# A change to a kernel

A Trainium2 kernel in raw Bass. Each change is traced through the code before it is run; then its result is given, and at the end why.

## The inputs

From the reference program:

~~~python
kernel_name = 'mk_cond_seq_d2_seqx_r8_93f5f1'
~~~

The reference program's inputs, by name, type and shape:

~~~text
x: float32 [32, 128, 128]
cond_2048: float32 [32, 256]
mask_BxS_ik0: int32 [32, 128]
mask_BxSx1_fk1: float32 [32, 128, 1]
L0_cond_norm_scale: float32 [128]
L0_cond_norm_bias: float32 [128]
L0_cond_Wq: float32 [128, 128]
L0_cond_bq: float32 [128]
L0_cond_Wk: float32 [128, 128]
L0_cond_bk: float32 [128]
L0_cond_Wv: float32 [128, 128]
L0_cond_bv: float32 [128]
L0_cond_film_emb_W: float32 [256, 256]
L0_cond_film_emb_b: float32 [256]
L0_cond_film_norm_scale: float32 [128]
L0_cond_film_norm_bias: float32 [128]
L0_cond_film_out_W: float32 [128, 128]
L0_cond_film_out_b: float32 [128]
L1_cond_ln_w: float32 [128]
L1_cond_ln_b: float32 [128]
L1_cond_Wq: float32 [128, 128]
L1_cond_bq: float32 [128]
L1_cond_Wk: float32 [128, 128]
L1_cond_bk: float32 [128]
L1_cond_Wv: float32 [128, 128]
L1_cond_bv: float32 [128]
L1_cond_W_emb: float32 [256, 256]
L1_cond_b_emb: float32 [256]
L1_cond_ln2_w: float32 [128]
L1_cond_ln2_b: float32 [128]
L1_cond_W_out: float32 [128, 128]
L1_cond_b_out: float32 [128]
~~~

## The kernel

This version passes the check below. Parts that the changes do not touch are left out, as marked.

~~~python
from contextlib import ExitStack
import concourse.bass as bass
from concourse import mybir
F32 = mybir.dt.float32
F16 = mybir.dt.float16
BF16 = mybir.dt.bfloat16
I32 = mybir.dt.int32
ALU = mybir.AluOpType
ACT = mybir.ActivationFunctionType
AX = mybir.AxisListType
NSEQ, T, D, E = 32, 128, 128, 256
HEADS = (16, 8)
G = 4
SPL = NSEQ // G
NSTEP = 2 * SPL
EPS = 1e-5
Q, K, V, O = range(4)
NV = 10
V_G1, V_B1, V_BS, V_BT, V_G2, V_B2 = range(4, NV)
def cond_attention(nc, x, cond, mask0, mask1, vectors, weights, emb_w, out):
    ctx = ExitStack()
    with ctx:
        def sb(name, shape, dt=F32):
            return ctx.enter_context(nc.sbuf_tensor(name, shape, dt))
        def two(name, shape, dt=F32):
            return [sb(f"{name}{p}", shape, dt) for p in (0, 1)]
        def sem(name):
            return ctx.enter_context(nc.semaphore(name))
        ident = sb("ident", [128, 128])
# ... lines 30 to 40 left out
        w_emb = sb("w_emb", [128, 2, 2, 256])
# ... lines 42 to 72 left out
        xs = sb("xs", [128, NSTEP * G, 128])
        x_now = two("x_now", [128, G, 128])
        x_sums = two("x_sums", [128, G, 6])
        x_stat = two("x_stat", [128, G, 2])
        x_adj = two("x_adj", [128, 2, G])
# ... lines 78 to 82 left out
        q_nmax_t = two("q_nmax_t", [64, 128], F16)
        eq_t = two("eq_t", [128, 512])
# ... lines 85 to 88 left out
        ekn_t = two("ekn_t", [128, 512])
        ek = two("ek", [128, 512])
        v_sb = two("v_sb", [128, 512])
        attn = [two(f"attn{l}_", [128, G, 128 + HEADS[l]]) for l in (0, 1)]
        q_rsum = two("q_rsum", [128, G, 16])
        y_sb = two("y_sb", [128, 512])
        y_sums = two("y_sums", [128, G, 6])
        y_stat = two("y_stat", [128, G, 2])
        y_adj = two("y_adj", [128, 2, G])
        y_rstd = two("y_rstd", [128, G])
        yn = two("yn", [128, G, 128])
        u_t = two("u_t", [128, 512])
        tanh_t = two("tanh_t", [128, 512])
        h_t = two("h_t", [128, 512])
        bank = [ctx.enter_context(nc.psum_tensor(f"bank{b}", [128, 512], F32)) for b in range(8)]
        b_xt, b_q, b_k, b_v, b_kv, b_y0, b_y1, b_out = bank
        b_y = (b_y0, b_y1)
        x_copied = [sem(f"x_copied{i}") for i in (0, 1)]
        x_in = [sem(f"x_in{i}") for i in range(4)]
        x_now_in = [sem(f"x_now_in{i}") for i in (0, 1)]
        w_in = [sem(f"w_in{l}") for l in (0, 1)]
        vec_in, emb_in, cond_in, mask_in, brow_in, mrow_in = (
            sem(n) for n in ("vec_in", "emb_in", "cond_in", "mask_in", "brow_in", "mrow_in"))
        setup = ("ones ident shapes0 shapes1 pool_link mask_parts mask_ones ones16 "
                 "cond_half cols cond_tanh cond_silu cond_cols film valid0 valid_cols dve_link "
                 "cols_ps valid_ps cond_ps film_ps")
        R = {n: sem("r_" + n) for n in setup.split()}
        RL = {n: [sem(f"r_{n}{l}") for l in (0, 1)]
              for n in "w_gain w_hi w_lo shift bias_ps bias_hi biases".split()}
        names = ("xsums xstat xadj xrstd xnorm xt xh xl qm qmax qmaxt qmaxT qc eq k kmax kexp krsum ekn ekt ek "
                 "v vs kv at y qrsum ynorm ysums ystat yadj yrstd z zt u th h out res dout")
        S = {n: sem("s_" + n) for n in names.split()}
        def wait(eng, name, value):
            if isinstance(value, int) and value <= 0:
                return
            eng.wait_ge(S[name], value)
        def wait_apart(eng, *pairs):
            on_register = [(name, eng.lower_val(value)) for name, value in pairs
                           if not isinstance(value, int)]
            for name, value in pairs:
                if isinstance(value, int):
                    wait(eng, name, value)
            if on_register:
                eng.wait_ge(R["ones"], 1)
            for name, value in on_register:
                eng.wait_ge(S[name], value)
        def bodies(eng, body, extra):
            def single(t, extra=None):
                body(t, t // 2, t % 2, *[(s // SPL if 0 <= s < NSTEP else None) for s in (t + 1, t, t - 1, t - 2, t - 3)],
                     extra=extra or (lambda point: None))
            def loop(first, end, layer):
                with eng.Fori(0, (end - first) // 2) as pair:
                    for j in (0, 1):
                        body(pair * 2 + (first + j), pair + first // 2, j, *[layer] * 5)
            single(0, extra)
            for t in range(1, 4):
                single(t)
            loop(4, SPL, 0)
            for t in range(SPL, NSTEP + 3):
                single(t)
        def cols(t, n):
            return bass.ds(t * n, n)
        def one(i):
            return slice(i * 128, (i + 1) * 128)
        def flat(ap):
            return ap.rearrange("p b d -> p (b d)")
        def by_seq(ap):
            return ap.rearrange("p (b d) -> p b d", b=G)
        block = ctx.enter_context(nc.Block())
        @block.sync
        def _(sp):
            def load_x(dst, g, n, s):
                sp.dma_start(dst, x[g * G:(g + n) * G].rearrange("b t d -> t b d")).then_inc(s, 16)
            load_x(x_now[0][:, :, :], 0, 1, x_now_in[0])
            sp.dma_start(w_raw[:, 0], weights[:, 0]).then_inc(w_in[0], 16)
            sp.dma_start(bias_row[0:1], vectors[:, 0:4, :].rearrange("l v d -> l (v d)").unsqueeze(0)
                         ).then_inc(brow_in, 16)
            load_x(x_now[1][:, :, :], 1, 1, x_now_in[1])
            sp.dma_start(cond_sb[:, :], cond).then_inc(cond_in, 16)
            sp.wait_ge(R["mask_ones"], 1)
            for j in (0, 1):
                sp.dma_start(mask_rows[j:j + 1, :], ones_rows[:, j, :]).then_inc(mrow_in, 16)
            sp.wait_ge(R["mask_parts"], 1)
            for l in (0, 1):
                for j in (0, 1):
                    sp.dma_start(mask_rows[2 + j:3 + j, l * NSEQ * T:(l + 1) * NSEQ * T], mparts[:, 2 * l + j, :]
                                 ).then_inc(mrow_in, 16)
            sp.dma_start(w_raw[:, 1], weights[:, 1]).then_inc(w_in[1], 16)
            load_x(xs[:, 2 * G:3 * G, :], 2, 1, x_in[2])
            sp.dma_start(w_emb[:, :, :, :], emb_w).then_inc(emb_in, 16)
            for i in (0, 1):
                load_x(xs[:, i * G:(i + 1) * G, :], i, 1, x_in[i])
            load_x(xs[:, 3 * G:NSEQ, :], 3, SPL - 3, x_in[3])
            def copy(s, p, *written):
                wait_apart(sp, ("xsums", s - 1), ("xnorm", s - 1), *written)
                sp.dma_start(x_now[p][:, :, :], xs[:, cols(s, G), :]).then_inc(x_copied[p], 16)
            for i in (2, 3):
                sp.wait_ge(x_in[i], 16)
                copy(i, i % 2)
            with sp.Fori(0, SPL // 2 - 2) as pair:
                for j in (0, 1):
                    copy(pair * 2 + (4 + j), j)
            with sp.Fori(0, SPL // 2) as pair:
                for j in (0, 1):
                    copy(pair * 2 + (SPL + j), j, ("res", pair * 2 + (1 + j)))
            with sp.Fori(0, SPL // 2) as pair:
                for j in (0, 1):
                    wait_apart(sp, ("res", pair * 2 + (SPL + 1 + j)))
                    sp.dma_start(out[bass.ds((pair * 2 + j) * G, G)].rearrange("b t d -> t b d"),
                                 xs[:, cols(pair * 2 + (SPL + j), G), :]).then_inc(S["dout"], 16)
            sp.wait_ge(S["dout"], 16 * SPL)
        @block.gpsimd
        def _(pool):
            made = [0]
            def step(ins):
                made[0] += 1
                ins.then_inc(R["pool_link"], 1)
                pool.wait_ge(R["pool_link"], made[0])
            nc.gpsimd.memset(ones[:], 1.0).then_inc(R["ones"], 1)
            pool.wait_ge(R["ones"], 1)
            nc.gpsimd.memset(neg_half[:], -0.5)
            step(nc.gpsimd.affine_select(out=ident[:], in_=ones[:, 0:128], pattern=[[-1, 128]], base=0,
                                         channel_multiplier=1, compare_op=ALU.is_equal, fill=0.0))
            nc.gpsimd.tensor_copy(ident16[:], ident[:]).then_inc(R["ident"], 1)
            def shapes(l):
                h, dh = HEADS[l], 128 // HEADS[l]
                step(nc.gpsimd.affine_select(out=head_of[l][:], in_=ones[:, 0:h], pattern=[[-dh, h]], base=0,
                                             channel_multiplier=1, compare_op=ALU.is_ge, fill=0.0))
                step(nc.gpsimd.affine_select(out=head_of[l][:], in_=head_of[l][:], pattern=[[dh, h]], base=dh - 1,
                                             channel_multiplier=-1, compare_op=ALU.is_ge, fill=0.0))
                step(nc.gpsimd.affine_select(out=spread[l][:], in_=ones[0:G * h, :], pattern=[[1, 512]], base=0,
                                             channel_multiplier=-dh, compare_op=ALU.is_ge, fill=0.0))
                step(nc.gpsimd.affine_select(out=spread[l][:], in_=spread[l][:], pattern=[[-1, 512]], base=dh - 1,
                                             channel_multiplier=dh, compare_op=ALU.is_ge, fill=0.0))
                step(nc.gpsimd.tensor_copy(same_head[l][:, :].rearrange("c (h e) -> c h e", h=h),
                                           head_of[l][:, :].unsqueeze(2).broadcast_to([128, h, dh])))
                step(nc.gpsimd.tensor_copy(attn[l][0][:, :, 128:128 + h],
                                           head_of[l][:, :].unsqueeze(1).broadcast_to([128, G, h])))
                nc.gpsimd.tensor_copy(attn[l][1][:, :, 128:128 + h],
                                      head_of[l][:, :].unsqueeze(1).broadcast_to([128, G, h])
                                      ).then_inc(R[f"shapes{l}"], 1)
            def rstd(name, adj, rstd_, s):
                wait(pool, name + "adj", s + 1)
                nc.gpsimd.tensor_tensor(rstd_[:, :], adj[:, 1, :], neg_half[:, :], ALU.pow).then_inc(
                    S[name + "rstd"], 1)
            def norm(name, src, adj, rstd_, dst, s, done, *free):
                wait_apart(pool, (name + "rstd", s + 1), *free)
                for i in range(G):
                    last = nc.gpsimd.tensor_scalar(dst[:, i, :], src[:, i, :], adj[:, 0, i:i + 1], rstd_[:, i:i + 1],
                                                   ALU.add, ALU.mult)
                last.then_inc(S[done], 1)
            rstd("x", x_adj[0], x_rstd[0], 0)
            norm("x", x_now[0], x_adj[0], x_rstd[0], xn[0], 0, "xnorm")
            shapes(0)
            def body(t, m, p, n, a, b, c, d, extra=lambda point: None):
                q = 1 - p
                if n is not None:
                    rstd("x", x_adj[q], x_rstd[q], t + 1)
                    norm("x", x_now[q], x_adj[q], x_rstd[q], xn[q], t + 1, "xnorm", ("xt", t))
                if c is not None:
                    rstd("y", y_adj[p], y_rstd[p], t - 2)
                    norm("y", by_seq(y_sb[p][:, :]), y_adj[p], y_rstd[p], yn[p], t - 2, "z",
                         ("zt", t - 3))
                if a is not None:
                    wait_apart(pool, ("krsum", t + 1), ("ekt", t - 1))
                    for i in range(G):
                        last = nc.gpsimd.tensor_scalar(ekn_t[p][:, one(i)], ek_t[p][:, one(i)],
                                                       k_rsum[p][:, i:i + 1], 1.0, ALU.mult, ALU.mult)
                    last.then_inc(S["ekn"], 1)
                extra(0)
            bodies(pool, body, lambda point: shapes(1))
        @block.vector
        def _(dve):
            made = [0]
            def step(ins):
                made[0] += 1
                ins.then_inc(R["dve_link"], 1)
                dve.wait_ge(R["dve_link"], made[0])
            def sums_of(name, src, sums, which=range(G)):
                for i in which:
                    last = nc.vector.bn_stats(sums[:, i, :], src(i))
                if i == G - 1:
                    last.then_inc(S[name + "sums"], 1)
            def stats_of(name, sums, stat, s):
                wait_apart(dve, (name + "sums", s + 1))
                for i in range(G):
                    last = nc.vector.bn_aggr(stat[:, i, :], sums[:, i, :])
                last.then_inc(S[name + "stat"], 1)
            def vec(l, v):
                return vec_cols[:, l * NV + v:l * NV + v + 1]
            def weights_of(l):
                dve.wait_ge(R["ones"], 1)
                dve.wait_ge(w_in[l], 16)
                nc.vector.tensor_scalar(w_gain[:, l], w_raw[:, l, 0:3], vec(l, V_G1), 1.0, ALU.mult,
                                        ALU.mult).then_inc(RL["w_gain"][l], 1)
                nc.vector.tensor_scalar(shift_rep[:, l, :], ones[:, 0:4], vec(l, V_B1), 1.0, ALU.mult,
                                        ALU.mult).then_inc(RL["shift"][l], 1)
            def low_parts(l):
                dve.wait_ge(RL["w_hi"][l], 1)
                nc.vector.tensor_tensor(w_lo[:, l], w_gain[:, l], w_hi[:, l], ALU.subtract).then_inc(RL["w_lo"][l], 1)
            def biases_of(l, ps, ps_bq):
                dve.wait_ge(RL["bias_ps"][l], 1)
                step(nc.vector.tensor_copy(bias_hi[:, l], ps[0:4, :]))
                step(nc.vector.tensor_scalar(bias_part[:, l], bias_hi[:, l], plus_minus[:, 0:1], 1.0, ALU.mult,
                                             ALU.mult))
                step(nc.vector.scalar_tensor_tensor(out=bias2[:, l].rearrange("r n d -> r (n d)"), in0=ps[0:4, :],
                                                    scalar=ident[0:4, 1:2], in1=bias_part[:, l], op0=ALU.mult,
                                                    op1=ALU.add))
                nc.vector.tensor_scalar(k_rows[:, l], bias2[:, l, K], ones_34[:, 0:1], 1.0, ALU.add, ALU.mult)
                nc.vector.tensor_tensor(bq_col[:, l:l + 1], ps_bq, vec(l, Q), ALU.add).then_inc(RL["biases"][l], 1)
# ... lines 299 to 301 left out
            dve.wait_ge(R["cols_ps"], 1)
            nc.vector.tensor_copy(vec_cols[:, :], b_xt[:, 0:2 * NV]).then_inc(R["cols"], 1)
            dve.wait_ge(R["cols"], 1)
            weights_of(0)
            def first_stats(s):
                dve.wait_ge(x_now_in[s], 16)
                sums_of("x", lambda i: x_now[s][:, i, :], x_sums[s])
                stats_of("x", x_sums[s], x_stat[s], s)
# ... lines 310 to 313 left out
            step(nc.vector.tensor_scalar(valid_raw[:, :], mask0_i[:, :], 1, 1.0, ALU.not_equal, ALU.mult))
            nc.vector.tensor_scalar(mparts[:, 2, :], mterm1[:, :], -999424.0, 1.0, ALU.mult, ALU.mult)
            nc.vector.tensor_scalar(mparts[:, 3, :], mterm1[:, :], -576.0, 1.0, ALU.mult,
                                    ALU.mult).then_inc(R["mask_parts"], 1)
            step(nc.vector.tensor_reduce(n_valid[:, 0:1], valid_raw[:, :], AX.X, ALU.add))
            low_parts(0)
            step(nc.vector.reciprocal(n_valid[:, 1:2], n_valid[:, 0:1]))
            step(nc.vector.tensor_scalar(n_valid[:, 2:3], n_valid[:, 1:2], 0.0, 1.0, ALU.mult, ALU.mult))
            nc.vector.tensor_scalar(valid0[:, :], valid_raw[:, :], n_valid[:, 2:3], None, ALU.add
                                    ).then_inc(R["valid0"], 1)
            dve.wait_ge(R["ident"], 1)
            nc.vector.tensor_tensor(ones_34[:, :], ident[0:4, 2:3], ident[0:4, 3:4], ALU.add)
            step(nc.vector.tensor_tensor(plus_minus[:, :], ident[0:4, 0:1], ident[0:4, 1:2], ALU.subtract))
            biases_of(0, b_q, b_v[:, 0:1])
            first_stats(1)
            def extra_setup(point):
                if point == 0:
                    dve.wait_ge(R["valid_ps"], 1)
                    nc.vector.tensor_copy(valid[:, :], b_kv[:, 0:2 * NSEQ]).then_inc(R["valid_cols"], 1)
                    dve.wait_ge(cond_in, 16)
                    nc.vector.tensor_scalar(cond_half[:, :], cond_sb[:, :], 0.5, 1.0, ALU.mult, ALU.mult
                                            ).then_inc(R["cond_half"], 1)
                    weights_of(1)
                elif point == 1:
                    dve.wait_ge(R["cond_tanh"], 1)
                    nc.vector.scalar_tensor_tensor(out=cond_silu[:, :], in0=cond_tanh[:, :], scalar=1.0,
                                                   in1=cond_half[:, :], op0=ALU.add, op1=ALU.mult
                                                   ).then_inc(R["cond_silu"], 1)
                    low_parts(1)
                    dve.wait_ge(R["cond_ps"], 1)
                    nc.vector.tensor_copy(cond_t[:, :, :], b_out[:, 0:64].rearrange("c (k b) -> c k b", k=2)
                                          ).then_inc(R["cond_cols"], 1)
                else:
                    biases_of(1, b_kv, b_y1[:, 0:1])
                    film_columns()
            def film_columns():
                dve.wait_ge(R["film_ps"], 1)
                for l in (0, 1):
                    film = slice(l * NSEQ, (l + 1) * NSEQ)
                    sc, sh = b_y0[:, l * 64:l * 64 + 32], b_y0[:, l * 64 + 32:l * 64 + 64]
                    step(nc.vector.tensor_scalar(film_1s[:, film], sc, vec(l, V_BS), 1.0, ALU.add, ALU.add))
                    nc.vector.tensor_scalar(film_a[:, film], film_1s[:, film], vec(l, V_G2), 0.5, ALU.mult, ALU.mult)
                    step(nc.vector.tensor_scalar(film_2s[:, film], film_1s[:, film], vec(l, V_B2), 1.0,
                                                 ALU.mult, ALU.mult))
                    step(nc.vector.scalar_tensor_tensor(out=film_3s[:, film], in0=sh, scalar=vec(l, V_BT),
                                                        in1=film_2s[:, film], op0=ALU.add, op1=ALU.add))
                    last = nc.vector.tensor_scalar(film_b[:, film], film_3s[:, film], 0.5, 1.0, ALU.mult, ALU.mult)
                last.then_inc(R["film"], 1)
            def body(t, m, p, n, a, b, c, d, extra=lambda point: None):
                q = 1 - p
                later = not isinstance(t, int) or t + 2 < NSTEP
                def later_sums(*which):
                    if later:
                        sums_of("x", lambda i: x_now[p][:, i, :], x_sums[p], which)
                if later:
                    dve.wait_ge(x_copied[p], (m + 1) * 16)
                later_sums(0, 1)
                if a is not None:
                    wait(dve, "xh", t + 1)
                    wait(dve, "qc", t - 1)
                    nc.vector.tensor_tensor(xl_t[p][:, :], b_xt[:, :], xh_t[p][:, :], ALU.subtract
                                            ).then_inc(S["xl"], 1)
                extra(0)
                if b is not None:
                    wait(dve, "kv", t)
                    wait(dve, "y", t - 2)
                    nc.vector.tensor_tensor(attn[b][q][:, :, 0:128], by_seq(b_kv[:, :]),
                                            same_head[b][:, :].unsqueeze(1).broadcast_to([128, G, 128]),
                                            ALU.mult).then_inc(S["at"], 1)
                later_sums(2)
                if a is not None:
                    h = HEADS[a]
                    wait(dve, "k", t + 1)
                    wait(dve, "kexp", t - 1)
                    nc.vector.tensor_reduce(k_nmax[p][:, :], by_seq(b_k[:, :]), AX.X, ALU.max, negate=True
                                            ).then_inc(S["kmax"], 1)
                    wait(dve, "qm", t + 1)
                    nc.vector.tensor_reduce(q_nmax[p][:, 0:G * h], b_q[:, :].rearrange("t (g e) -> t g e", g=G * h),
                                            AX.X, ALU.max, negate=True).then_inc(S["qmax"], 1)
                if d is not None:
                    wait(dve, "th", t - 2)
                    wait(dve, "out", t - 3)
                    nc.vector.scalar_tensor_tensor(out=h_t[q][:, :], in0=tanh_t[q][:, :], scalar=1.0,
                                                   in1=u_t[q][:, :], op0=ALU.add, op1=ALU.mult).then_inc(S["h"], 1)
                later_sums(3)
                if a is not None:
                    wait(dve, "qmaxt", t + 1)
                    nc.vector.tensor_copy(q_nmax_t[p][0:G * h, :], b_q[0:G * h, 0:64].bitcast(F16)
                                          ).then_inc(S["qmaxT"], 1)
                extra(1)
                if b is not None:
                    hb = HEADS[b]
                    wait(dve, "y", t)
                    for e in (0, 1):
                        last = nc.vector.reciprocal(
                            q_rsum[q][:, 2 * e:2 * e + 2, 0:hb],
                            b_y[e][:, 0:2 * (128 + hb)].rearrange("t (b e) -> t b e", b=2)[:, :, 128:128 + hb])
                    last.then_inc(S["qrsum"], 1)
                if a is not None:
                    wait(dve, "kexp", t + 1)
                    wait(dve, "ekn", t - 1)
                    nc.vector.reciprocal(k_rsum[p][:, :], k_sum[p][:, :]).then_inc(S["krsum"], 1)
                if b is not None:
                    wait(dve, "qrsum", t)
                    wait(dve, "z", t - 2)
                    for e in (0, 1):
                        last = nc.vector.tensor_tensor(
                            y_sb[q][:, 256 * e:256 * e + 256].rearrange("t (b h e) -> t b h e", b=2, h=hb),
                            b_y[e][:, 0:2 * (128 + hb)].rearrange("t (b e) -> t b e", b=2)[:, :, 0:128]
                            .rearrange("t b (h e) -> t b h e", h=hb),
                            q_rsum[q][:, 2 * e:2 * e + 2, 0:hb].unsqueeze(3).broadcast_to([128, 2, hb, 128 // hb]),
                            ALU.mult)
                    last.then_inc(S["ynorm"], 1)
                if later:
                    wait(dve, "xadj", t + 1)
                    stats_of("x", x_sums[p], x_stat[p], t + 2)
                if b is not None:
                    wait(dve, "ynorm", t)
                    wait(dve, "yadj", t - 2)
                    sums_of("y", lambda i: y_sb[q][:, one(i)], y_sums[q])
                    stats_of("y", y_sums[q], y_stat[q], t - 1)
                extra(2)
                if d is not None:
                    wait(dve, "out", t - 2)
                    if isinstance(t, int) and t in (3, 4, 5):
                        dve.wait_ge(x_in[t - 3], 16)
                    nc.vector.tensor_tensor(flat(xs[:, cols(t + (SPL - 3 if d == 0 else -3), G), :]), b_out[:, :],
                                            flat(xs[:, cols(t - 3, G), :]), ALU.add).then_inc(S["res"], 1)
            bodies(dve, body, extra_setup)
        @block.scalar
        def _(act):
            act.dma_start(vec_rows[:, :], vectors.rearrange("l v d -> (l v) d")).then_inc(vec_in, 16)
            act.dma_start(mask0_i[:, :], mask0).then_inc(mask_in, 16)
            act.dma_start(mask1_f[:, :], mask1.rearrange("b t one -> b (t one)")).then_inc(mask_in, 16)
            def adjust(name, stat, adj, s):
                wait(act, name + "stat", s + 1)
                nc.scalar.activation(adj[:, 1, :], stat[:, :, 1], ACT.Copy, bias=EPS)
                nc.scalar.activation(adj[:, 0, :], stat[:, :, 0], ACT.Copy, scale=-1.0).then_inc(S[name + "adj"], 1)
            def high_parts(l):
                act.wait_ge(RL["w_gain"][l], 1)
                nc.scalar.copy(w_hi[:, l], w_gain[:, l]).then_inc(RL["w_hi"][l], 1)
            high_parts(0)
            for s in (0, 1):
                adjust("x", x_stat[s], x_adj[s], s)
            def extra_setup(point):
                if point == 0:
                    act.wait_ge(R["cond_half"], 1)
                    nc.scalar.activation(cond_tanh[:, :], cond_half[:, :], ACT.Tanh).then_inc(R["cond_tanh"], 1)
                    high_parts(1)
                elif point == 1:
                    act.wait_ge(R["valid_cols"], 1)
                else:
                    act.wait_ge(RL["biases"][1], 1)
                    act.wait_ge(R["film"], 1)
            def body(t, m, p, n, a, b, c, d, extra=lambda point: None):
                q = 1 - p
                if b is not None:
                    wait(act, "ekt", t)
                    wait(act, "kv", t - 2)
                    nc.scalar.copy(ek[q][:, :], b_k[:, :]).then_inc(S["ek"], 1)
                if a is not None:
                    wait(act, "xt", t + 1)
                    wait(act, "qc", t - 1)
                    nc.scalar.copy(xh_t[p][:, :], b_xt[:, :]).then_inc(S["xh"], 1)
                if c is not None:
                    adjust("y", y_stat[p], y_adj[p], t - 2)
                extra(0)
                if b is not None:
                    wait(act, "qc", t)
                    wait(act, "y", t - 2)
                    nc.scalar.activation(eq_t[q][:, :], b_q[:, :], ACT.Exp, bias=bq_col[:, b:b + 1]
                                         ).then_inc(S["eq"], 1)
                if d is not None:
                    wait(act, "u", t - 2)
                    nc.scalar.activation(tanh_t[q][:, :], u_t[q][:, :], ACT.Tanh).then_inc(S["th"], 1)
                if a is not None:
                    wait(act, "kmax", t + 1)
                    wait(act, "ekn", t - 1)
                    for i in range(G):
                        last = nc.scalar.activation(ek_t[p][:, one(i)], b_k[:, one(i)],
                                                    ACT.Exp, bias=k_nmax[p][:, i:i + 1],
                                                    accum_out=k_sum[p][:, i:i + 1])
                    last.then_inc(S["kexp"], 1)
                extra(1)
                if a is not None:
                    wait(act, "v", t + 1)
                    wait(act, "kv", t - 1)
                    for i in range(G):
                        last = nc.scalar.activation(v_sb[p][:, one(i)], b_v[:, one(i)],
                                                    ACT.Copy, scale=valid[:, bass.ds(t * G + i, 1)])
                    last.then_inc(S["vs"], 1)
                if c is not None:
                    wait(act, "zt", t - 1)
                    wait(act, "h", t - 3)
                    for i in range(G):
                        col = (t - 2) * G + i
                        last = nc.scalar.activation(u_t[p][:, one(i)], b_xt[:, one(i)],
                                                    ACT.Identity, bias=film_b[:, bass.ds(col, 1)],
                                                    scale=film_a[:, bass.ds(col, 1)])
                    last.then_inc(S["u"], 1)
                if not isinstance(t, int) or t + 2 < NSTEP:
                    adjust("x", x_stat[p], x_adj[p], t + 2)
                extra(2)
            bodies(act, body, extra_setup)
        @block.tensor
        def _(pe):
            mm = nc.tensor.matmul
            def bias_products(l, ps, ps_bq):
                pe.wait_ge(brow_in, 16)
                pe.wait_ge(w_in[l], 16)
                pe.wait_ge(RL["shift"][l], 1)
                mm(ps[0:4, :], ones[0:1, 0:4], bias_row[0:1, l], start=True, stop=False)
                mm(ps[0:4, 0:384], shift_rep[:, l, :], w_raw[:, l, 0:3].rearrange("c n d -> c (n d)"),
                   start=False, stop=True)
                mm(ps_bq, w_raw[:, l, Q], shift_rep[:, l, 0:1], start=True, stop=True).then_inc(RL["bias_ps"][l], 1)
            pe.wait_ge(R["ident"], 1)
            pe.wait_ge(vec_in, 16)
            nc.tensor.transpose(b_xt[:, 0:2 * NV], vec_rows[:, :], ident[0:2 * NV, 0:2 * NV]).then_inc(R["cols_ps"], 1)
            bias_products(0, b_q, b_v[:, 0:1])
            pe.wait_ge(R["cols"], 1)
            def extra_setup(point):
                if point == 0:
                    pe.wait_ge(R["valid0"], 1)
                    nc.tensor.transpose(b_kv[:, 0:32], valid0[:, :], ident[0:32, 0:32])
                    nc.tensor.transpose(b_kv[:, 32:64], mask1_f[:, :], ident[0:32, 0:32]).then_inc(R["valid_ps"], 1)
                    pe.wait_ge(RL["biases"][0], 1)
                    pe.wait_ge(RL["w_lo"][0], 1)
                    pe.wait_ge(R["ones16"], 1)
                    pe.wait_ge(mrow_in, 96)
                elif point == 1:
                    pe.wait_ge(R["shapes0"], 1)
                    pe.wait_ge(R["valid_cols"], 1)
                    bias_products(1, b_kv, b_y1[:, 0:1])
                else:
                    pe.wait_ge(R["cond_silu"], 1)
                    for k in (0, 1):
                        last = nc.tensor.transpose(b_out[:, 32 * k:32 + 32 * k], cond_silu[:, 128 * k:128 * k + 128],
                                                   ident[0:32, 0:32])
                    last.then_inc(R["cond_ps"], 1)
                    pe.wait_ge(R["cond_cols"], 1)
                    pe.wait_ge(emb_in, 16)
                    for l in (0, 1):
                        for part in (0, 1):
                            o = l * 64 + part * 32
                            for k in (0, 1):
                                last = mm(b_y0[:, o:o + 32], w_emb[:, l, k, part * 128:part * 128 + 128],
                                          cond_t[:, k, :], start=(k == 0), stop=(k == 1))
                    last.then_inc(R["film_ps"], 1)
                    pe.wait_ge(R["film"], 1)
                    pe.wait_ge(RL["biases"][1], 1)
                    pe.wait_ge(RL["w_lo"][1], 1)
                    pe.wait_ge(R["shapes1"], 1)
            def add_bias(ps, l, n, stop=False):
                mm(by_seq(ps[:, :]), ones16[:, :], bias2[0:2, l, n].unsqueeze(1).broadcast_to([2, G, 128]),
                   start=True, stop=stop)
            def body(t, m, p, n, a, b, c, d, extra=lambda point: None):
                q = 1 - p
                if b is not None:
                    wait(pe, "ekn", t)
                    wait(pe, "kexp", t)
                    for i in range(G):
                        last = nc.tensor.transpose(b_k[:, one(i)], ekn_t[q][:, one(i)], ident[:, :])
                    last.then_inc(S["ekt"], 1)
                if a is not None:
                    wait(pe, "xnorm", t + 1)
                    wait(pe, "u", t - 2)
                    for i in range(G):
                        last = nc.tensor.transpose(b_xt[:, one(i)], xn[p][:, i, :], ident[:, :])
                    last.then_inc(S["xt"], 1)
                if b is not None:
                    wait(pe, "ek", t)
                    wait(pe, "vs", t)
                    wait(pe, "at", t - 1)
                    for i in range(G):
                        l, r = (v_sb[q], ek[q]) if b == 0 else (ek[q], v_sb[q])
                        last = mm(b_kv[:, one(i)], l[:, one(i)], r[:, one(i)], start=True, stop=True)
                    last.then_inc(S["kv"], 1)
                if a is not None:
                    h = HEADS[a]
# ... lines 593 to 599 left out
                    wait(pe, "xl", t + 1)
                    mm(b_k[:, :], wh[:, K], xl_t[p][:, :], start=False, stop=True).then_inc(S["k"], 1)
                    wait(pe, "eq", t)
                    add_bias(b_q, a, Q)
                    for i in range(G):
                        last = mm(b_q[:, one(i)], xh_t[p][:, one(i)], wh[:, Q], start=False, stop=(i == G - 1))
                    last.then_inc(S["qm"], 1)
                if b is not None:
                    w = 128 + HEADS[b]
                    wait(pe, "at", t)
                    wait(pe, "eq", t)
                    wait(pe, "ynorm", t - 1)
                    for i in range(G):
                        o = (i % 2) * w
                        last = mm(b_y[i // 2][:, o:o + w], eq_t[q][:, one(i)], attn[b][q][:, i, :],
                                  start=True, stop=True)
                    last.then_inc(S["y"], 1)
                if a is not None:
                    wait_apart(pe, ("qmax", t + 1))
                    nc.tensor.transpose(b_q[0:G * h, 0:64].bitcast(F16), q_nmax[p][:, 0:G * h], ident16[:, :]
                                        ).then_inc(S["qmaxt"], 1)
                    wait(pe, "vs", t)
                    add_bias(b_v, a, V)
                    for i in range(G):
                        mm(b_v[:, one(i)], xh_t[p][:, one(i)], wh[:, V], start=False, stop=False)
                        mm(b_v[:, one(i)], xh_t[p][:, one(i)], wl[:, V], start=False, stop=False)
                        last = mm(b_v[:, one(i)], xl_t[p][:, one(i)], wh[:, V], start=False, stop=(i == G - 1))
                    last.then_inc(S["v"], 1)
                if c is not None:
# ... lines 629 to 633 left out
                if a is not None:
                    extra(1)
                    wait(pe, "qmaxT", t + 1)
                    mm(b_q[:, :], wh[:, Q], xh_t[p][:, :], start=True, stop=False)
                    mm(b_q[:, :], wl[:, Q], xh_t[p][:, :], start=False, stop=False)
                    mm(b_q[:, :], wh[:, Q], xl_t[p][:, :], start=False, stop=False)
                    for i in range(G):
                        last = mm(b_q[:, one(i)], spread[a][:, one(i)], q_nmax_t[p][0:G * h, :], start=False,
                                  stop=(i == G - 1))
                    last.then_inc(S["qc"], 1)
                extra(2)
                if d is not None:
                    wait(pe, "h", t - 2)
                    wait(pe, "res", t - 3)
                    add_bias(b_out, d, O)
                    for i in range(G):
                        last = mm(b_out[:, one(i)], h_t[q][:, one(i)], w_raw[:, d, O], start=False, stop=(i == G - 1))
                    last.then_inc(S["out"], 1)
            bodies(pe, body, extra_setup)
_VECTORS = [["bq", "bk", "bv", "film_out_b", "norm_scale", "norm_bias", "film_emb_b", "film_norm_scale",
             "film_norm_bias"],
            ["bq", "bk", "bv", "b_out", "ln_w", "ln_b", "b_emb", "ln2_w", "ln2_b"]]
_WEIGHTS = [["Wq", "Wk", "Wv", "film_out_W"], ["Wq", "Wk", "Wv", "W_out"]]
_EMB = ["film_emb_W", "W_emb"]
def kernel(**inputs):
# ... lines 659 to 661 left out
    def of(l, name):
        return _np.asarray(inputs[f"L{l}_cond_{name}"])
# ... lines 664 to 674 left out
    for name, value in given.items():
        a = _np.ascontiguousarray(value)
        arrays[f"in_{name}_dram"] = a
        aps[name] = nc.dram_tensor(f"in_{name}_dram", a.shape, mybir.dt.from_np(a.dtype), kind="ExternalInput").ap()
    out = nc.dram_tensor("out_0_dram", (NSEQ, T, D), F32, kind="ExternalOutput").ap()
# ... lines 680 to 684 left out
~~~

## The check

Each version is built for the chip and then run in the instruction-level simulator with its race detector on. The run must end, and the outputs must be finite and agree with the reference within bounds. A version can fail by a data race, a semaphore race, a deadlock, NaN or inf, wrong values, a read of memory that it has not written, or a refusal by the build. The simulator fills memory that was never written with NaN and refuses most reads of bytes that still belong to an earlier tile. The race detector takes semaphore waits and drains, with what follows from them, as order. Queue order serves between TensorE's matmuls and transposes, except in the row-tile case below; on another engine it does not order a compute instruction's write after an earlier compute instruction's read, whatever the distance. It also counts as data races, when nothing orders them, two engines on one PSUM bank and 32-partition quadrant, reads included; two matmuls from different row tiles of one tiling mode into one bank and quadrant; and two Pool instructions in which different Q7 cores both read or both write the same 16 partitions, the cores being counted from each operand's start partition. A wait on an engine's compute instruction covers its earlier compute instructions. Most reads of SBUF or PSUM bytes last written under another tensor's name are refused, padding included.

## Change 1, to the kernel above

~~~diff
--- before.py
+++ after.py
@@ -100,11 +100,11 @@
         u_t = two("u_t", [128, 512])
         tanh_t = two("tanh_t", [128, 512])
         h_t = two("h_t", [128, 512])
-        bank = [ctx.enter_context(nc.psum_tensor(f"bank{b}", [128, 512], F32)) for b in range(8)]
-        b_xt, b_q, b_k, b_v, b_kv, b_y0, b_y1, b_out = bank
-        b_y = (b_y0, b_y1)
+        b_xt, b_q, b_k, b_v, b_kv, b_out = (
+            ctx.enter_context(nc.psum_tensor("b_" + n, [128, 512], F32)) for n in ("xt", "q", "k", "v", "kv", "out"))
+        b_y = ctx.enter_context(nc.psum_tensor("b_y", [128, G, 256], F32))
         x_copied = [sem(f"x_copied{i}") for i in (0, 1)]
-        x_in = [sem(f"x_in{i}") for i in range(4)]
+        x_in = [sem(f"x_in{i}") for i in (0, 1)]
         x_now_in = [sem(f"x_now_in{i}") for i in (0, 1)]
         w_in = [sem(f"w_in{l}") for l in (0, 1)]
         vec_in, emb_in, cond_in, mask_in, brow_in, mrow_in = (
@@ -157,13 +157,15 @@
         block = ctx.enter_context(nc.Block())
         @block.sync
         def _(sp):
-            def load_x(dst, g, n, s):
-                sp.dma_start(dst, x[g * G:(g + n) * G].rearrange("b t d -> t b d")).then_inc(s, 16)
-            load_x(x_now[0][:, :, :], 0, 1, x_now_in[0])
+            def group(array, g):
+                return array[cols(g, G)].rearrange("b t d -> t b d")
+            def for_residual(g, p):
+                sp.dma_start(xs[:, cols(g, G), :], group(x, g)).then_inc(x_in[p], 16)
+            sp.dma_start(x_now[0][:, :, :], group(x, 0)).then_inc(x_now_in[0], 16)
             sp.dma_start(w_raw[:, 0], weights[:, 0]).then_inc(w_in[0], 16)
             sp.dma_start(bias_row[0:1], vectors[:, 0:4, :].rearrange("l v d -> l (v d)").unsqueeze(0)
                          ).then_inc(brow_in, 16)
-            load_x(x_now[1][:, :, :], 1, 1, x_now_in[1])
+            sp.dma_start(x_now[1][:, :, :], group(x, 1)).then_inc(x_now_in[1], 16)
             sp.dma_start(cond_sb[:, :], cond).then_inc(cond_in, 16)
             sp.wait_ge(R["mask_ones"], 1)
             for j in (0, 1):
@@ -174,28 +176,25 @@
                     sp.dma_start(mask_rows[2 + j:3 + j, l * NSEQ * T:(l + 1) * NSEQ * T], mparts[:, 2 * l + j, :]
                                  ).then_inc(mrow_in, 16)
             sp.dma_start(w_raw[:, 1], weights[:, 1]).then_inc(w_in[1], 16)
-            load_x(xs[:, 2 * G:3 * G, :], 2, 1, x_in[2])
             sp.dma_start(w_emb[:, :, :, :], emb_w).then_inc(emb_in, 16)
-            for i in (0, 1):
-                load_x(xs[:, i * G:(i + 1) * G, :], i, 1, x_in[i])
-            load_x(xs[:, 3 * G:NSEQ, :], 3, SPL - 3, x_in[3])
-            def copy(s, p, *written):
+            def next_input(s, p, src, *written):
                 wait_apart(sp, ("xsums", s - 1), ("xnorm", s - 1), *written)
-                sp.dma_start(x_now[p][:, :, :], xs[:, cols(s, G), :]).then_inc(x_copied[p], 16)
-            for i in (2, 3):
-                sp.wait_ge(x_in[i], 16)
-                copy(i, i % 2)
-            with sp.Fori(0, SPL // 2 - 2) as pair:
+                sp.dma_start(x_now[p][:, :, :], src).then_inc(x_copied[p], 16)
+            with sp.Fori(0, SPL // 2 - 1) as pair:
                 for j in (0, 1):
-                    copy(pair * 2 + (4 + j), j)
+                    s = pair * 2 + (2 + j)
+                    next_input(s, j, group(x, s))
+                    for_residual(s - 2, j)
+            for g in (SPL - 2, SPL - 1):
+                for_residual(g, g % 2)
             with sp.Fori(0, SPL // 2) as pair:
                 for j in (0, 1):
-                    copy(pair * 2 + (SPL + j), j, ("res", pair * 2 + (1 + j)))
+                    s = pair * 2 + (SPL + j)
+                    next_input(s, j, xs[:, cols(s, G), :], ("res", pair * 2 + (1 + j)))
             with sp.Fori(0, SPL // 2) as pair:
                 for j in (0, 1):
                     wait_apart(sp, ("res", pair * 2 + (SPL + 1 + j)))
-                    sp.dma_start(out[bass.ds((pair * 2 + j) * G, G)].rearrange("b t d -> t b d"),
-                                 xs[:, cols(pair * 2 + (SPL + j), G), :]).then_inc(S["dout"], 16)
+                    sp.dma_start(group(out, pair * 2 + j), xs[:, cols(pair * 2 + (SPL + j), G), :]).then_inc(S["dout"], 16)
             sp.wait_ge(S["dout"], 16 * SPL)
         @block.gpsimd
         def _(pool):
@@ -325,9 +324,9 @@
             nc.vector.tensor_tensor(ones_34[:, :], ident[0:4, 2:3], ident[0:4, 3:4], ALU.add)
             step(nc.vector.tensor_tensor(plus_minus[:, :], ident[0:4, 0:1], ident[0:4, 1:2], ALU.subtract))
             biases_of(0, b_q, b_v[:, 0:1])
-            first_stats(1)
             def extra_setup(point):
                 if point == 0:
+                    first_stats(1)
                     dve.wait_ge(R["valid_ps"], 1)
                     nc.vector.tensor_copy(valid[:, :], b_kv[:, 0:2 * NSEQ]).then_inc(R["valid_cols"], 1)
                     dve.wait_ge(cond_in, 16)
@@ -344,13 +343,13 @@
                     nc.vector.tensor_copy(cond_t[:, :, :], b_out[:, 0:64].rearrange("c (k b) -> c k b", k=2)
                                           ).then_inc(R["cond_cols"], 1)
                 else:
-                    biases_of(1, b_kv, b_y1[:, 0:1])
+                    biases_of(1, b_kv, b_y[:, 2, 0:1])
                     film_columns()
             def film_columns():
                 dve.wait_ge(R["film_ps"], 1)
                 for l in (0, 1):
                     film = slice(l * NSEQ, (l + 1) * NSEQ)
-                    sc, sh = b_y0[:, l * 64:l * 64 + 32], b_y0[:, l * 64 + 32:l * 64 + 64]
+                    sc, sh = b_y[:, 0, l * 64:l * 64 + 32], b_y[:, 0, l * 64 + 32:l * 64 + 64]
                     step(nc.vector.tensor_scalar(film_1s[:, film], sc, vec(l, V_BS), 1.0, ALU.add, ALU.add))
                     nc.vector.tensor_scalar(film_a[:, film], film_1s[:, film], vec(l, V_G2), 0.5, ALU.mult, ALU.mult)
                     step(nc.vector.tensor_scalar(film_2s[:, film], film_1s[:, film], vec(l, V_B2), 1.0,
@@ -365,9 +364,10 @@
                 def later_sums(*which):
                     if later:
                         sums_of("x", lambda i: x_now[p][:, i, :], x_sums[p], which)
-                if later:
+                if later and b is not None:
                     dve.wait_ge(x_copied[p], (m + 1) * 16)
-                later_sums(0, 1)
+                if b is not None:
+                    later_sums(0, 1)
                 if a is not None:
                     wait(dve, "xh", t + 1)
                     wait(dve, "qc", t - 1)
@@ -380,7 +380,8 @@
                     nc.vector.tensor_tensor(attn[b][q][:, :, 0:128], by_seq(b_kv[:, :]),
                                             same_head[b][:, :].unsqueeze(1).broadcast_to([128, G, 128]),
                                             ALU.mult).then_inc(S["at"], 1)
-                later_sums(2)
+                if b is not None:
+                    later_sums(2)
                 if a is not None:
                     h = HEADS[a]
                     wait(dve, "k", t + 1)
@@ -395,20 +396,13 @@
                     wait(dve, "out", t - 3)
                     nc.vector.scalar_tensor_tensor(out=h_t[q][:, :], in0=tanh_t[q][:, :], scalar=1.0,
                                                    in1=u_t[q][:, :], op0=ALU.add, op1=ALU.mult).then_inc(S["h"], 1)
-                later_sums(3)
-                if a is not None:
-                    wait(dve, "qmaxt", t + 1)
-                    nc.vector.tensor_copy(q_nmax_t[p][0:G * h, :], b_q[0:G * h, 0:64].bitcast(F16)
-                                          ).then_inc(S["qmaxT"], 1)
+                if b is not None:
+                    later_sums(3)
                 extra(1)
                 if b is not None:
                     hb = HEADS[b]
                     wait(dve, "y", t)
-                    for e in (0, 1):
-                        last = nc.vector.reciprocal(
-                            q_rsum[q][:, 2 * e:2 * e + 2, 0:hb],
-                            b_y[e][:, 0:2 * (128 + hb)].rearrange("t (b e) -> t b e", b=2)[:, :, 128:128 + hb])
-                    last.then_inc(S["qrsum"], 1)
+                    nc.vector.reciprocal(q_rsum[q][:, :, 0:hb], b_y[:, :, 128:128 + hb]).then_inc(S["qrsum"], 1)
                 if a is not None:
                     wait(dve, "kexp", t + 1)
                     wait(dve, "ekn", t - 1)
@@ -416,14 +410,14 @@
                 if b is not None:
                     wait(dve, "qrsum", t)
                     wait(dve, "z", t - 2)
-                    for e in (0, 1):
-                        last = nc.vector.tensor_tensor(
-                            y_sb[q][:, 256 * e:256 * e + 256].rearrange("t (b h e) -> t b h e", b=2, h=hb),
-                            b_y[e][:, 0:2 * (128 + hb)].rearrange("t (b e) -> t b e", b=2)[:, :, 0:128]
-                            .rearrange("t b (h e) -> t b h e", h=hb),
-                            q_rsum[q][:, 2 * e:2 * e + 2, 0:hb].unsqueeze(3).broadcast_to([128, 2, hb, 128 // hb]),
-                            ALU.mult)
-                    last.then_inc(S["ynorm"], 1)
+                    nc.vector.tensor_tensor(
+                        y_sb[q][:, :].rearrange("t (b h e) -> t b h e", b=G, h=hb),
+                        b_y[:, :, 0:128].rearrange("t b (h e) -> t b h e", h=hb),
+                        q_rsum[q][:, :, 0:hb].unsqueeze(3).broadcast_to([128, G, hb, 128 // hb]),
+                        ALU.mult).then_inc(S["ynorm"], 1)
+                if b is None:
+                    dve.wait_ge(x_copied[p], (m + 1) * 16)
+                    later_sums(*range(G))
                 if later:
                     wait(dve, "xadj", t + 1)
                     stats_of("x", x_sums[p], x_stat[p], t + 2)
@@ -435,8 +429,8 @@
                 extra(2)
                 if d is not None:
                     wait(dve, "out", t - 2)
-                    if isinstance(t, int) and t in (3, 4, 5):
-                        dve.wait_ge(x_in[t - 3], 16)
+                    if d == 0:
+                        dve.wait_ge(x_in[q], (m - 1 + p) * 16)
                     nc.vector.tensor_tensor(flat(xs[:, cols(t + (SPL - 3 if d == 0 else -3), G), :]), b_out[:, :],
                                             flat(xs[:, cols(t - 3, G), :]), ALU.add).then_inc(S["res"], 1)
             bodies(dve, body, extra_setup)
@@ -453,10 +447,10 @@
                 act.wait_ge(RL["w_gain"][l], 1)
                 nc.scalar.copy(w_hi[:, l], w_gain[:, l]).then_inc(RL["w_hi"][l], 1)
             high_parts(0)
-            for s in (0, 1):
-                adjust("x", x_stat[s], x_adj[s], s)
+            adjust("x", x_stat[0], x_adj[0], 0)
             def extra_setup(point):
                 if point == 0:
+                    adjust("x", x_stat[1], x_adj[1], 1)
                     act.wait_ge(R["cond_half"], 1)
                     nc.scalar.activation(cond_tanh[:, :], cond_half[:, :], ACT.Tanh).then_inc(R["cond_tanh"], 1)
                     high_parts(1)
@@ -494,6 +488,9 @@
                                                     ACT.Exp, bias=k_nmax[p][:, i:i + 1],
                                                     accum_out=k_sum[p][:, i:i + 1])
                     last.then_inc(S["kexp"], 1)
+                    h = HEADS[a]
+                    wait(act, "qmaxt", t + 1)
+                    nc.scalar.copy(q_nmax_t[p][0:G * h, :], b_q[0:G * h, 0:64].bitcast(F16)).then_inc(S["qmaxT"], 1)
                 extra(1)
                 if a is not None:
                     wait(act, "v", t + 1)
@@ -543,7 +540,7 @@
                 elif point == 1:
                     pe.wait_ge(R["shapes0"], 1)
                     pe.wait_ge(R["valid_cols"], 1)
-                    bias_products(1, b_kv, b_y1[:, 0:1])
+                    bias_products(1, b_kv, b_y[:, 2, 0:1])
                 else:
                     pe.wait_ge(R["cond_silu"], 1)
                     for k in (0, 1):
@@ -556,7 +553,7 @@
                         for part in (0, 1):
                             o = l * 64 + part * 32
                             for k in (0, 1):
-                                last = mm(b_y0[:, o:o + 32], w_emb[:, l, k, part * 128:part * 128 + 128],
+                                last = mm(b_y[:, 0, o:o + 32], w_emb[:, l, k, part * 128:part * 128 + 128],
                                           cond_t[:, k, :], start=(k == 0), stop=(k == 1))
                     last.then_inc(R["film_ps"], 1)
                     pe.wait_ge(R["film"], 1)
@@ -568,12 +565,6 @@
                    start=True, stop=stop)
             def body(t, m, p, n, a, b, c, d, extra=lambda point: None):
                 q = 1 - p
-                if b is not None:
-                    wait(pe, "ekn", t)
-                    wait(pe, "kexp", t)
-                    for i in range(G):
-                        last = nc.tensor.transpose(b_k[:, one(i)], ekn_t[q][:, one(i)], ident[:, :])
-                    last.then_inc(S["ekt"], 1)
                 if a is not None:
                     wait(pe, "xnorm", t + 1)
                     wait(pe, "u", t - 2)
@@ -610,8 +601,7 @@
                     wait(pe, "eq", t)
                     wait(pe, "ynorm", t - 1)
                     for i in range(G):
-                        o = (i % 2) * w
-                        last = mm(b_y[i // 2][:, o:o + w], eq_t[q][:, one(i)], attn[b][q][:, i, :],
+                        last = mm(b_y[:, i, 0:w], eq_t[q][:, one(i)], attn[b][q][:, i, :],
                                   start=True, stop=True)
                     last.then_inc(S["y"], 1)
                 if a is not None:
@@ -642,6 +632,12 @@
                                   stop=(i == G - 1))
                     last.then_inc(S["qc"], 1)
                 extra(2)
+                if a is not None:
+                    wait(pe, "ekn", t + 1)
+                    wait(pe, "kexp", t + 1)
+                    for i in range(G):
+                        last = nc.tensor.transpose(b_k[:, one(i)], ekn_t[p][:, one(i)], ident[:, :])
+                    last.then_inc(S["ekt"], 1)
                 if d is not None:
                     wait(pe, "h", t - 2)
                     wait(pe, "res", t - 3)
~~~

### Trace

1. Hunks, in order.
- PSUM: six one-bank tensors plus `b_y` [128, 4, 256]; `x_in` goes from four semaphores to two.
- SP: new `group` and `for_residual`; `x_now` for s = 2..7 comes from DRAM; residual loads into `xs` count on `x_in[p]`; the store uses `group(out, …)`.
- DVE setup: `first_stats(1)` moves into `extra(0)`; bias and film reads go to `b_y[:, 2, 0:1]` and `b_y[:, 0, …]`.
- DVE body: `x_copied` wait and `later_sums` guarded by `b`; the `qmaxT` copy is removed; one reciprocal and one multiply over `b_y`; new block `if b is None`; new `x_in[q]` wait.
- ACT: the second `adjust` moves into `extra(0)`; the `q_nmax_t` copy arrives.
- PE: `b_y` indices; the `ekt` transposes move from the head of body t+1 to the tail of body t.

Lines of the PE body and of `kernel` are left out; nothing below rests on them.

2. PSUM layout. Six banks plus 4 × 256 × 4 = 4096 B, two banks, gives eight. Slices i = 0, 1 lie in the first bank of `b_y`, i = 2, 3 in the second. `w` is 144 or 136, below 256, so no matmul output crosses a bank. Each has `start=True, stop=True`, so cleared bits harm no open group. DVE reads columns 0:128+hb, all written after `wait(dve, "y", t)`. PE rewrites after `wait(pe, "ynorm", t - 1)`. In setup the film matmuls write slice 0 while `biases_of(1)` may read slice 2: different banks, no collision.

3. The `q_nmax_t` copy on ACT. It reads `b_q` as F16 after `qmaxt` ≥ t+1, a legal PSUM read with an SBUF output. Can DVE be on that bank? Its reduce raises `qmax`, and PE waits for `qmax` before the transpose. PE overwrites `b_q` only after `wait(pe, "qmaxT", t + 1)`. The previous reader of `q_nmax_t[p]` is the `qc` matmul of step t−2, covered by `wait(act, "qc", t - 1)`. Closed.

4. The moved `ekt` block. At the tail of body t PE waits `ekn` ≥ t+1 and `kexp` ≥ t+1 and writes `b_k`. ACT's exp is covered directly, and DVE's `kmax` read precedes `kexp`. The counts keep their meaning: body 0 gives 1, which ACT's `wait(act, "ekt", t)` needs at t = 1. Pool's `("ekt", t - 1)` covers the reader of `ekn_t[p]` from step t−2. Is there a cycle? `ekn` needs `krsum`, which needs `kexp` and `y` ≥ t, both fed by PE work ahead of the tail. `out` comes later, and DVE waits for it after `krsum`. No cycle forms.

5. Body 0 after the moves. `xsums` counts group 0, group 1 (in `extra(0)`), then group 2; `xadj` has the same order. Besides DVE's own `xsums`, `first_stats(1)` waits only on `x_now_in[1]`, so ACT's `adjust` and Pool's `rstd` proceed. ACT's copy needs `kmax` and `qmax`, which DVE issues before `extra(1)` waits on `cond_ps`. The overwrite of `x_sums[0]` is ordered through `xnorm` back to `xstat` 1. Body 0 completes.

6. `x_copied` in the middle. `x_copied[0]` gets s = 2, 4, …, 14 and `x_copied[1]` gets s = 3, …, 15: seven DMAs each, 112 in total. DVE waits (m+1)·16: t = 1 → 16, t = 2 → 32, t = 13 → 112. Each next copy on parity p waits `xsums` ≥ s−1, raised after DVE's wait on the previous copy, so one DMA is in flight per semaphore. Sound up to t = 13.

7. `x_in` counts. SP issues, in order: next(2), res(0), next(3), res(1), next(4), res(2), next(5), res(3), next(6), res(4), next(7), res(5), res(6), res(7). DVE waits `x_in[q]` ≥ (m−1+p)·16: t = 3 → `x_in[0]` ≥ 16 for group 0; t = 4 → `x_in[1]` ≥ 16; t = 5 → `x_in[0]` ≥ 32; t = 10 → `x_in[1]` ≥ 64 for group 7. The totals match the four loads per semaphore.

8. Can different increments meet the wait at t = 3? `for_residual` has no wait of its own, and SP never waits on `x_in`. res(2) follows next(4), which waits `xsums` ≥ 3 and `xnorm` ≥ 3; neither depends on `x_in[0]`, whose first wait is the one at t = 3. Further, DVE's body 3 opens with `x_copied[1]` ≥ 32, raised by next(5), which SP issues after res(2). So on every schedule both res(0) and res(2) are issued before DVE waits for 16, and nothing orders res(0)'s completion before res(2)'s increments. The Trainium skill, DMA: Bandwidth & Descriptors, states that completion is not first-in first-out per issuing engine, and that with two DMAs on one semaphore the later one's early increments can fill the count. The wait for 16 therefore does not single out group 0, and the read `xs[:, cols(t - 3, G), :]` rests on it. This is a semaphore race at t = 3. It repeats at t = 4 with res(1) and res(3), and res(4) and res(6) on `x_in[0]` are likewise unordered.

9. The new block at the end of the pipeline. `single(t)` runs to NSTEP + 2 = 18, and `b` comes from s = t−1, which is None when s ≥ 16. So `b is None` holds at t = 0, 17 and 18. The line `dve.wait_ge(x_copied[p], (m + 1) * 16)` in that block is not guarded by `later`; only `later_sums` is. At t = 17, m = 8 and p = 1, so DVE waits for 144, while step 6 gave a final value of 112. The wait is never met. The residual add of t = 17 stands behind it, `res` stops at 14, and SP's store loop stalls at `res` ≥ 15. This hang is certain if the run gets that far.

10. Remaining places. The second SP loop reads `xs` group s = 8..15 after `res` ≥ s−7, raised by the add of t = s−5 that writes it. `group(out, …)` gives the same slice as before. The dynamic DRAM offsets cover groups 0..7, inside NSEQ = 32.

11. Weighing. Two faults stand. The hang at t = 17 is certain but late. The ambiguous wait on `x_in[0]` comes at t = 3, and step 8 showed that the order of issue forces both DMAs ahead of that wait on every schedule, so the ambiguity is in the structure and not in the timing. The race detector should meet it fourteen bodies before the hang. The forecast is a semaphore race on `x_in`, with the deadlock at t = 17 as the outcome should that wait go unreported.

Verdict before the run: it fails with a semaphore race (chance of passing: 1 in 100).

### Result

The version deadlocked.

~~~text
DeadlockException: Deadlock detected!
simulate(): machine quiescent with 5 timeline(s) still parked — deadlock:
  The program has branches, so an instruction said to be still to come may never run.
  Core 0: DVE is stuck at I-1379 (EventSemaphore, just before kernel.py:434): x_copied1 (Sem101) is 112 and must be >= 144. Everything found on this core that adds to it has run; SP I-172 (DMACopy, kernel.py:182) is the last in program order.
  Core 0: ACT is stuck at I-3184 (EventSemaphore, just after kernel.py:482): barrier_Pool_Activation_PE_DVE_SP_release (Sem97) is 0 and must be >= 1. PL I-3193 (EventSemaphore) would add 4, but comes 1 instruction after I-3192, where PL is stuck.
  Core 0: PE is stuck at I-3172 (EventSemaphore, just before kernel.py:564): s_h (Sem185) is 15 and must be >= 16. DVE I-1383 (TensorScalarPtr, kernel.py:397) would add 1, but comes 3 instructions after I-1379, where DVE is stuck.
  Core 0: PL is stuck at I-3192 (EventSemaphore, just after kernel.py:236): barrier_Pool_Activation_PE_DVE_SP_gather (Sem96) is 1 and must be >= 4. SP I-3189 (Drain) would add 1, but comes 11 instructions after I-3203, where SP is stuck; 2 more instructions would add to it.
  Core 0: SP is stuck at I-3203 (FusedRegOps, just before kernel.py:197): s_res (Sem187) is 14 and must be >= 15. DVE I-1380 (TensorTensor, kernel.py:434) would add 1, but comes 1 instruction after I-1379, where DVE is stuck; 1 more instruction would add to it.
~~~

## Trying a fix

Step 9 found this fault: DVE is stuck at I-1379 because x_copied1 is 112 and must be >= 144, which leaves s_res at 14. The wait has to obey `later`. Step 8's loads on `x_in`, unreported here, also get a wait for the predecessor.

~~~diff
--- before.py
+++ after.py
@@ -161,4 +161,5 @@
                 return array[cols(g, G)].rearrange("b t d -> t b d")
             def for_residual(g, p):
+                sp.wait_ge(x_in[p], (g - p) * 8)
                 sp.dma_start(xs[:, cols(g, G), :], group(x, g)).then_inc(x_in[p], 16)
             sp.dma_start(x_now[0][:, :, :], group(x, 0)).then_inc(x_now_in[0], 16)
@@ -416,5 +417,5 @@
                         q_rsum[q][:, :, 0:hb].unsqueeze(3).broadcast_to([128, G, hb, 128 // hb]),
                         ALU.mult).then_inc(S["ynorm"], 1)
-                if b is None:
+                if later and b is None:
                     dve.wait_ge(x_copied[p], (m + 1) * 16)
                     later_sums(*range(G))
~~~

At t = 17 and 18 DVE now skips the wait, and t = 0 keeps it. Before loads 2, 4 and 6 on `x_in[0]`, SP waits for 16, 32 and 48, likewise on `x_in[1]`, so later increments follow those that DVE counts. The first register wait is for 0 and passes at once. The residual loads depend on no compute, so no cycle forms. A race hidden by the deadlock is the remaining risk; a pass is likely. Chance of passing: 86 in 100.

The patched version passed the check.

The run confirms that the hang is gone; the patch was not run on a chip. `if later and b is None:` cures it. The wait in `for_residual` adds order whose need no run shows: residual loads of one parity can no longer be in flight together. "The residual loads depend on no compute" is false: each loop load follows `next_input`'s waits on `xsums` and `xnorm`. No cycle forms because the new wait concerns loads already issued.

## Why change 1 failed

The rule comes from the code: a wait value must not exceed the total of the increments that can reach the semaphore. Before the change `if later:` guarded the `x_copied` wait, so steps without a next input skipped it. A chip would hang too, since no instruction supplies the missing increments; the Trainium skill, Debugging Trainium Hangs, names unsatisfiable semaphore waits as a cause of hangs.

The trace in hindsight. Step 9 found the cause with the right numbers. Step 11 went wrong in ranking: "The race detector should meet it fourteen bodies before the hang." The failing run went past the `x_in[0]` wait at t = 3 and on to t = 17 with no race reported. The hang needed only arithmetic and held on every schedule, while the race had not been shown to be unordered with the waits already passed counted in; step 11 itself allowed that the wait might go unreported.

Step 8's issue order is right, but "This is a semaphore race" is not borne out, nor are its repeats at t = 4 and for res(4) and res(6), nor step 11's "Two faults stand". Forced issue order does not by itself force a failure; harm on a chip needs some of res(2)'s increments to fill the count while res(0)'s data is still landing.

The Trainium skill, DMA: Bandwidth & Descriptors, warns of two DMAs on one semaphore, but the same page states that a DMA engine's increment lands only after that engine's earlier writes. Step 8 missed this: DVE's wait `x_copied[1]` ≥ 32 at the head of body 3 is completed by next(5), issued after res(0) and res(2), so it may already cover both loads if these 128-partition DMAs all use the 16 engines. The patched version puts a wait of SP between the loads of one parity and no longer rests on this. Whether the failing version's order harms a chip is not run.

To carry over. When a new branch in a software-pipelined body tests that a stage is absent (`b is None`), list every step where it holds, at the tail as well as the head, and compare each wait value with the semaphore's final total. A wait that the run reaches and that can never be met fails on every schedule; a race has first to be shown to be unordered, with the waits already passed counted in.
